# A change to a kernel

A Trainium2 kernel in Tile for eight cores. Each change is traced through the code before it is run; then its result is given, and at the end why.

## The inputs

The reference program's inputs, by name, type and shape, before any split over the cores:

~~~text
x: bfloat16 [32, 128, 64, 64]
L0_conv_kernels: bfloat16 [4, 128, 128, 3, 3]
L0_conv_fc_w: bfloat16 [4, 128]
L0_conv_fc_b: bfloat16 [4]
L1_attn_w_down: bfloat16 [16, 128]
L1_attn_b_down: bfloat16 [16]
L1_attn_in_proj_w: bfloat16 [48, 16]
L1_attn_in_proj_b: bfloat16 [48]
L1_attn_out_proj_w: bfloat16 [16, 16]
L1_attn_out_proj_b: bfloat16 [16]
L1_attn_w_up: bfloat16 [128, 16]
L1_attn_b_up: bfloat16 [128]
L1_attn_gate: bfloat16 [1]
L1_attn_ln_gamma: bfloat16 [128]
L1_attn_ln_beta: bfloat16 [128]
L1_ffn_W: bfloat16 [128, 128]
L1_ffn_V: bfloat16 [128, 128]
L1_ffn_gamma: bfloat16 [128]
L1_ffn_beta: bfloat16 [128]
~~~

## The kernel

This version passes the check below. Parts that the changes do not touch are left out, as marked.

~~~python
import numpy as np
import ml_dtypes
from concourse import mybir, bass
from concourse.libnrt import (
    PhysicalAddress,
    get_dma_mask_from_physical,
    logical_to_physical_core_id,
)
F32 = mybir.dt.float32
BF = mybir.dt.bfloat16
ACTF = mybir.ActivationFunctionType
ALU = mybir.AluOpType
NB, T = 4, 4096
WARM = 6
L = 32
NC_ = T // L
def input_shard_spec():
    return {"x": (("core_a", "core_b", "hbm"), None, None, None)}
def _consts():
    p = np.arange(128)
# ... lines 21 to 52 stand in the diff
    pm = ((p[:, None] // 16) % 2 == np.arange(2)[None, :]).astype(np.float64)
    cf = np.concatenate([ga, rm, pm], axis=1).astype(np.float32)
    return cb, cf
class K:
    pass
def kernel(tc, ins, outs):
    nc = tc.nc
    out = outs[0]
    V, S, G, PE = nc.vector, nc.scalar, nc.gpsimd, nc.tensor
    cbn, cfn = _consts()
    cbd = nc.inline_tensor(cbn, name="cbn")
# ... lines 64 to 69 stand in the diff
    def mm(o, l, r, start=True, stop=True, **kw):
        return PE.matmul(o, lhsT=l, rhs=r, start=start, stop=stop, **kw)
    with tc.sbuf_pool(name="cst", bufs=1) as cp, tc.sbuf_pool(name="big", bufs=1) as bp:
        xt = [bp.tile([128, T + 8], BF, name=f"xt{b}") for b in range(NB)]
        Z = bp.tile([128, NB * (32 + T) + 8], BF, name="Z")
        for q in range(4):
            nc.sync.dma_start(
                out=xt[0][:, 1024 * q : 1024 * q + 1024],
                in_=ins["x"][0].rearrange("c h w -> c (h w)")[:, 1024 * q : 1024 * q + 1024],
            )
        cb = cp.tile([128, cbn.shape[1]], BF, name="cb")
        cf = cp.tile([128, cfn.shape[1]], F32, name="cf")
# ... lines 82 to 94 stand in the diff
            (q or nc.sync).dma_start(out=t[:], in_=src)
            return t
        kern = cp.tile([128, 4, 1152], BF, name="kern")
        with nc.allow_non_contiguous_dma(reason="tiny weights"):
            fcw = load("fcw", [128, 4], ins["L0_conv_fc_w"].rearrange("k c -> c k"))
            fcb = load("fcb", [128, 4], ins["L0_conv_fc_b"][:].unsqueeze(0).to_broadcast([128, 4]))
            nc.sync.dma_start(out=kern[:], in_=ins["L0_conv_kernels"].rearrange("k o i a b -> o k (i a b)"))
            wdn = load("wdn", [16, 128], ins["L1_attn_w_down"][:, :])
            bdn = load("bdn", [128, 16], ins["L1_attn_b_down"][:].unsqueeze(0).to_broadcast([128, 16]))
            ipw = ins["L1_attn_in_proj_w"]
            qk4 = cp.tile([4, 2, 4, 16], BF, name="qk4")
# ... lines 106 to 111 left out
            nc.sync.dma_start(out=xt[1][:, 0:T], in_=ins["x"][1].rearrange("c h w -> c (h w)"))
# ... lines 113 to 115 left out
            opb = load("opb", [16, 1], ins["L1_attn_out_proj_b"][:].unsqueeze(1))
            bup = load("bup", [128, 1], ins["L1_attn_b_up"][:].unsqueeze(1))
            gat = load("gat", [128, 1], ins["L1_attn_gate"][:].unsqueeze(0).to_broadcast([128, 1]))
            lng = load("lng", [128, 1], ins["L1_attn_ln_gamma"][:].unsqueeze(1))
            lnb = load("lnb", [128, 1], ins["L1_attn_ln_beta"][:].unsqueeze(1))
            bng = load("bng", [128, 1], ins["L1_ffn_gamma"][:].unsqueeze(1))
            bnb = load("bnb", [128, 1], ins["L1_ffn_beta"][:].unsqueeze(1))
        ffw = load("ffw", [128, 128], ins["L1_ffn_W"][:, :])
        ffv = load("ffv", [128, 128], ins["L1_ffn_V"][:, :])
        for b in range(2, NB):
            nc.sync.dma_start(out=xt[b][:, 0:T], in_=ins["x"][b].rearrange("c h w -> c (h w)"))
        S.preload_act_table_set("natural_log_exp_and_others")
        WA = cp.tile([128, 17], BF, name="WA")
# ... lines 129 to 135 stand in the diff
        sg = cp.tile([128, 1], F32, name="sg")
        shalf = cp.tile([128, 1], F32, name="shalf")
        epsc = cp.tile([128, 1], F32, name="epsc")
        V.memset(epsc[:], 1e-5)
        zrow = cp.tile([64, 16], BF, name="zrow")
        V.memset(zrow[:], 0.0)
        for b in range(NB):
            G.dma_start(out=xbd[b][4096:4160, :], in_=zrow[:])
        zs = cp.tile([1, 512], BF, name="zs")
# ... lines 145 to 150 stand in the diff
        for b in range(NB):
            V.memset(xt[b][:, T : T + 8], 0.0)
        from contextlib import ExitStack
        with ExitStack() as st:
            wk = st.enter_context(tc.sbuf_pool(name="wk", bufs=2))
# ... lines 156 to 166 stand in the diff
            VTs = [wk1.tile([128, 8, 144], BF, name=f"VT{i}") for i in range(NV)]
            VRs = [wk1.tile([128, 8, 32], BF, name=f"VR{i}") for i in range(NV)]
            for t_ in gps:
                G.memset(t_[:, 0:68], 0.0)
                G.memset(t_[:, 66 : 66 * 66].rearrange("p (h w) -> p h w", w=66)[:, :, 0:2], 0.0)
# ... lines 172 to 178 stand in the diff
                p = psM.tile([128, 512], F32, name="pm")
                mm(p[:, 0:16], wdn[:], ident[0:16, 0:16])
                V.tensor_copy(wdT[:], p[:, 0:16])
                p = psM.tile([128, 512], F32, name="pm")
                mm(p[:, 0:16], cen, wdT[:])
                V.tensor_copy(WA[:, 0:16], p[:, 0:16])
                V.tensor_copy(WA[:, 16:17], onec)
                qkR = wk1.tile([4, 2, 4, 8, 16], BF, name="qkR")
                for s_ in range(2):
                    for h in range(4):
                        V.tensor_copy(qkR[:, s_, h], qk4[:, s_, h].unsqueeze(1).to_broadcast([4, 8, 16]))
                for h in range(4):
                    p = psM.tile([128, 512], F32, name="pm")
                    mm(
                        p[:, 0:128],
                        qkR[:, 1, h].rearrange("p a b -> p (a b)"),
                        qkR[:, 0, h].rearrange("p a b -> p (a b)"),
                    )
                    V.scalar_tensor_tensor(MBD[:, h, :], p[:, 0:128], 0.5, bdm, ALU.mult, ALU.mult)
# ... lines 198 to 210 stand in the diff
                S.activation(sg[:], gat[:], ACTF.Exp, scale=-1.0)
                V.tensor_scalar(sg[:], sg[:], 1.0, None, ALU.add)
                V.reciprocal(sg[:], sg[:])
                V.tensor_scalar(shalf[:], sg[:], 0.5, None, ALU.mult)
                wupTP = wk1.tile([16, 128], BF, name="wupTP")
                p = psM.tile([128, 512], F32, name="pm")
                mm(p[0:16, 0:128], wupn[:], cen)
                V.tensor_copy(wupTP[:], p[0:16, 0:128])
                opx = wk1.tile([16, 4, 32], BF, name="opx")
                V.memset(opx[:], 0.0)
                V.tensor_copy(opx[:, :, 0:16], opw[:].unsqueeze(1).to_broadcast([16, 4, 16]))
                p = psM.tile([128, 512], F32, name="pm")
                mm(p[0:16, 0:1], opwT[:], ip16b(wk1, V, ipb))
                ovec = wk1.tile([16, 1], BF, name="ovec")
                V.tensor_tensor(ovec[:], p[0:16, 0:1], opb[:], ALU.add)
                V.tensor_copy(opx[:, :, 16:17], ovec[:].unsqueeze(1).to_broadcast([16, 4, 1]))
                bupx = wk1.tile([128, 4, 32], BF, name="bupx")
                V.memset(bupx[:], 0.0)
                V.tensor_copy(bupx[:, :, 16:17], bup[:].unsqueeze(1).to_broadcast([128, 4, 1]))
                p = psM.tile([128, 512], F32, name="pm")
                mm(p[:, 0:128], opx[:].rearrange("p a b -> p (a b)"), wupTP[:], True, False)
# ... lines 232 to 240 stand in the diff
                V.tensor_copy(wT[:], p[:, 0:128])
                p = psM.tile([128, 512], F32, name="pm")
                mm(p[:, 0:128], cen, wT[:])
                V.tensor_copy(wtT[:], p[:, 0:128])
                p = psM.tile([128, 512], F32, name="pm")
                mm(p[:, 0:128], wT[:], cen)
                V.tensor_copy(wt[:], p[:, 0:128])
                p = psM.tile([128, 512], F32, name="pm")
                mm(p[:, 0:128], ffv[:], ident)
                V.tensor_copy(vT[:], p[:, 0:128])
            CV = {}
            def conv_stats(b):
                x_ = xt[b]
                stt = wk.tile([128, 8, 6], F32, name="gst")
# ... lines 255 to 257 left out
            def conv_prep(b):
                x_ = xt[b]
                stt = CV[b]
                mv = wk3.tile([128, 2], F32, name="mv")
                V.bn_aggr(mv[:], stt[:])
                mq = wk.tile([128, 2], F32, name="mq")
                V.tensor_copy(mq[:, 0:1], mv[:, 0:1])
                V.scalar_tensor_tensor(mq[:, 1:2], mv[:, 0:1], mv[:, 0:1], mv[:, 1:2], ALU.mult, ALU.add)
                p = psM.tile([128, 512], F32, name="pm")
# ... lines 267 to 278 left out
                for q in range(4):
                    eng = V if b == 0 else G
                    eng.tensor_scalar(
                        gv[:, 16 * q : 16 * q + 16], xv[:, 16 * q : 16 * q + 16],
                        sm[:, 2:3], sm[:, 6:7], ALU.mult, ALU.add,
                    )
                CV[b] = (g_, sm, mv, gs)
            def conv_prep2(b):
                g_, sm, mv, gs = CV[b]
                V.tensor_scalar(sm[:, 3:4], mv[:, 0:1], gs[:, 0:1], sm[:, 2:3], ALU.subtract, ALU.mult)
                pb = wk.tile([128, 128], BF, name="pb")
                V.tensor_scalar(pb[:], sm[:, 3:4].to_broadcast([128, 128]), 1.0, None, ALU.mult)
                p = psM.tile([128, 512], F32, name="pm")
                mm(p[:, 4:8], pb[:], fcw[:])
                cz = wk.tile([128, 12], F32, name="cz")
                V.tensor_tensor(cz[:, 0:4], p[:, 4:8], fcb[:], ALU.add)
                S.activation(cz[:, 4:8], cz[:, 0:4], ACTF.Exp, scale=-1.0)
                V.tensor_scalar(cz[:, 4:8], cz[:, 4:8], 1.0, None, ALU.add)
                V.reciprocal(cz[:, 4:8], cz[:, 4:8])
                V.tensor_reduce(sm[:, 4:5], cz[:, 4:8], mybir.AxisListType.X, ALU.max)
                V.tensor_scalar(cz[:, 4:8], cz[:, 4:8], sm[:, 4:5], None, ALU.subtract)
                S.activation(cz[:, 8:12], cz[:, 4:8], ACTF.Exp)
                V.tensor_reduce(sm[:, 5:6], cz[:, 8:12], mybir.AxisListType.X, ALU.add)
                V.reciprocal(sm[:, 5:6], sm[:, 5:6])
                V.tensor_scalar(cz[:, 8:12], cz[:, 8:12], sm[:, 5:6], None, ALU.mult)
                ck = wk.tile([128, 4, 128], BF, name="ck")
                for k in range(4):
                    V.tensor_scalar(ck[:, k, :], ident, cz[:, 8 + k : 9 + k], None, ALU.mult)
                CV[b] = (g_, ck)
            def conv_prep3(b):
                g_, ck = CV[b]
                wd = wk.tile([128, 9, 128], BF, name="wd")
                kv = kern[:].rearrange("p k (i t) -> p k i t", t=9)
                for grp in ((0, 4), (4, 8), (8, 9)):
                    p = psM.tile([128, 512], F32, name="pm")
                    for ti, tap in enumerate(range(*grp)):
                        for k in range(4):
                            mm(p[:, 128 * ti : 128 * ti + 128], kv[:, k, :, tap], ck[:, k, :], k == 0, k == 3)
# ... lines 317 to 319 left out
            def conv_blk(b, blk):
                x_ = xt[b]
# ... lines 322 to 330 left out
                        tap == 0, tap == 8,
                    )
                V.tensor_tensor(x_[:, 512 * blk : 512 * blk + 512], p[:], x_[:, 512 * blk : 512 * blk + 512], ALU.add)
            def batch_tiles(b, o):
                o.fp = wk.tile([128, 1008], BF, name="fp")
                o.fe = wk.tile([128, 1008], BF, name="fe")
                o.fo = wk.tile([128, 1008], BF, name="fo")
                o.fpr = wk.tile([128, 7, 8, 16], BF, name="fpr")
                o.A = wk.tile([128, 32, 18], F32, name="A")
                o.sb = SBS[b % 2]
                o.ot, o.kv, o.es, o.vs, o.ln, o.sq = {}, {}, {}, {}, {}, {}
            def ln1_sq(b, o, k0, k1):
                x_ = xt[b]
                n = k1 - k0
                sq = wk.tile([128, 1280], BF, name="sq")
                for i in range(0, n, 5):
                    m = min(5, n - i)
                    xs = x_[:, 128 * (k0 + i) : 128 * (k0 + i + m)]
                    G.tensor_tensor(sq[:, 128 * i : 128 * (i + m)], xs, xs, ALU.mult)
                o.sq[k0] = sq
            def ln1_mm(b, o, k0, k1):
                x_ = xt[b]
                n = k1 - k0
                sq = o.sq[k0]
                p = psM.tile([128, 512], F32, name="pm")
                for i in range(n):
                    tk = 128 * (k0 + i)
                    mm(p[:, 18 * i : 18 * i + 17], x_[:, tk : tk + 128], WA[:])
                    mm(p[:, 18 * i + 17 : 18 * i + 18], sq[:, 128 * i : 128 * i + 128], onec)
                V.tensor_copy(o.A[:, k0:k1].rearrange("p i c -> p (i c)"), p[:, 0 : 18 * n])
            def ln1_fin(b, o):
                A = o.A
                vr = wk.tile([128, 32], F32, name="vr")
                V.tensor_tensor(vr[:], A[:, :, 16], A[:, :, 16], ALU.mult)
                V.tensor_tensor(vr[:], A[:, :, 17], vr[:], ALU.subtract)
                lv = wk.tile([128, 32], F32, name="lv")
# ... lines 367 to 383 stand in the diff
                        nc.sync.dma_start(
                            out=o.fp[32 * r + 16 * par : 32 * r + 16 * par + 16, :].rearrange("p (m d) -> p m d", d=16),
                            in_=xbd[b][t0 : t0 + 1008, :].rearrange("(m j) d -> j m d", j=16),
                        )
                for r in range(4):
                    for par in range(2):
                        t0 = 1008 * r + 72 * par
# ... lines 391 to 396 stand in the diff
                    V.tensor_scalar(o.fe[:, cs], o.fp[:, cs], pm[:, 0:1], None, ALU.mult)
                    V.tensor_scalar(o.fo[:, cs], o.fp[:, cs], pm[:, 1:2], None, ALU.mult)
                    G.tensor_copy(
                        o.fpr[:, w0 : w0 + nw],
                        o.fp[:, cs].rearrange("p (w c) -> p w c", c=144)[:, :, 128:144].unsqueeze(2).to_broadcast([128, nw, 8, 16]),
                    )
            ROUNDS = [[(0, 0), (0, 1), (1, 0)], [(1, 1), (2, 0), (2, 1)], [(3, 0), (3, 1), None]]
            cnt = [0]
            def kv_step(b, o, w):
                c0 = 144 * w
                vi = cnt[0] % NV
                cnt[0] += 1
                VT, VR = VTs[vi], VRs[vi]
                fp = o.fp
                pg = psM.tile([128, 512], F32, name="pm")
                for h in range(4):
                    mm(pg[:, 128 * h : 128 * h + 128], MBD[:, h, :], fp[:, c0 : c0 + 128])
                Gs = wk3.tile([128, 4, 128], BF, name="Gs")
                if cnt[0] % 2:
                    V.tensor_copy(Gs[:].rearrange("p a b -> p (a b)"), pg[:])
                else:
                    S.copy(Gs[:].rearrange("p a b -> p (a b)"), pg[:])
# ... lines 419 to 433 stand in the diff
                    ee[:, 0, :, 1:5].unsqueeze(3).to_broadcast([128, 8, 4, 4]), ALU.mult,
                )
                V.tensor_tensor(
                    VR[:, :, 0:16].rearrange("p s (h c) -> p s h c", c=4),
                    pvv[:, 1, :, 0:16].rearrange("p s (h c) -> p s h c", c=4),
# ... lines 439 to 491 stand in the diff
                OTs = wk.tile([128, 2, 144], BF, name="OTs")
                V.tensor_tensor(OTs[:], po[:, 0:288].rearrange("p (q c) -> p q c", q=2), o.sb[:, :, c0 : c0 + 144], ALU.mult)
                pd = psM.tile([128, 512], F32, name="pm")
                OTf = OTs[:].rearrange("p q c -> p (q c)")
                mm(pd[:, 0:288], dsel, OTf)
                o.pd = (pd, OTf)
            def ot_b(b, o, w):
                pd, OTf = o.pd
                ld = wk.tile([128, 288], F32, name="ld")
                S.activation(ld[:], pd[:, 0:288], ACTF.Ln)
                RB = wk.tile([128, 288], BF, name="RB")
                S.activation(RB[:], ld[:], ACTF.Exp, scale=-1.0)
                OT = (wk if w == 0 else wk4).tile([128, 2, 144], BF, name="OT0" if w == 0 else "OT")
                V.tensor_tensor(OT[:].rearrange("p q c -> p (q c)"), OTf, RB[:], ALU.mult)
                if w == 0:
                    V.tensor_scalar(OT[0:32, 0, 0:72], OT[0:32, 0, 0:72], 2.0, None, ALU.mult)
                if w == 6:
                    V.tensor_scalar(OT[96:128, 0, 72:144], OT[96:128, 0, 72:144], 2.0, None, ALU.mult)
                o.ot[w] = OT
# ... lines 511 to 514 left out
            def up_blk(b, o, w):
                g, k0 = w // 2, 2 * (w % 2)
                if k0 == 0:
                    o.vs[g] = wk.tile([128, 5, 4, 72], BF, name="vs")
                vs = o.vs[g]
# ... lines 520 to 539 stand in the diff
                        elif w < 6:
# ... lines 541 to 551 stand in the diff
                return nk, nr, 72 * nr
            def ln_b(b, o, g):
                nk, nr, n = gdim(g)
                vf = o.vs[g][:].rearrange("p k r c -> p (k r c)")
                sq = wk.tile([128, 1224], BF, name="sq2")
# ... lines 557 to 574 stand in the diff
                )
                o.ln[g] = rb
            def ln_c(b, o, g):
                x_ = xt[b]
                nk, nr, n = gdim(g)
                vs = o.vs[g]
                vf = vs[:].rearrange("p k r c -> p (k r c)")
                rb = o.ln[g]
                V.tensor_tensor(vf[:, 0:n], vf[:, 0:n], rb[:, 0:n], ALU.mult)
                V.tensor_scalar(vf[:, 0:n], vf[:, 0:n], lng[:, 0:1], lnb[:, 0:1], ALU.mult, ALU.add)
                sq = wk.tile([128, 5, 4, 72], BF, name="sq3")
                xg = gview(x_, 0, g)
                for k in range(0, nk, 2):
                    G.tensor_tensor(xg[:, k : k + 2], xg[:, k : k + 2], vs[:, k : k + 2], ALU.add)
                if g == 0:
                    G.tensor_tensor(x_[:, 0:72], x_[:, 0:72], vs[:, 4, 0, :], ALU.add)
                for k in range(0, nk, 2):
                    G.tensor_tensor(sq[:, k : k + 2], xg[:, k : k + 2], xg[:, k : k + 2], ALU.mult)
                if g == 0:
                    G.tensor_tensor(sq[:, 4, 0, :], x_[:, 0:72], x_[:, 0:72], ALU.mult)
                o.ln[g] = sq
            def ln_d(b, o, g):
                x_ = xt[b]
                nk, nr, n = gdim(g)
                sqf = o.ln[g][:].rearrange("p k r c -> p (k r c)")
                xg = gview(x_, 0, g)
# ... lines 601 to 617 stand in the diff
                    out=rf[:, 0:n], in_=r3d[b][g].rearrange("k p -> (k p)").unsqueeze(0)[:, 0:n].to_broadcast([128, n])
                )
                o.ln[g] = rb
            def ln_e(b, o, g):
                x_ = xt[b]
                nk, nr, n = gdim(g)
                rb = o.ln[g]
                z0 = (32 + T) * b + 32
                zg = gview(Z, z0, g)
                V.tensor_tensor(zg, gview(x_, 0, g), rb[:, 0:nk], ALU.mult)
                if g == 0:
                    V.tensor_tensor(Z[:, z0 : z0 + 72], x_[:, 0:72], rb[:, 4, 0, :], ALU.mult)
                for k in range(nk):
                    p = psM.tile([128, 512], F32, name="pm")
                    mm(p[:, 0:288], wtT[:], zg[:, k], True, True)
                    ncol = 288
                    if g == 0 and k == 0:
                        mm(p[:, 288:360], wtT[:], Z[:, z0 : z0 + 72], True, True, skip_group_check=True)
# ... lines 636 to 639 left out
                if g == 3:
                    mb_ = wk.tile([128, 2], F32, name="mvb")
# ... lines 642 to 669 left out
            for b in range(1, NB):
                n0 = 7 * (b - 1)
                for w, l in (PL1 if b == 1 else PL).items():
                    for it in l:
# ... lines 674 to 682 left out
                        elif it == "f":
                            at(n0 + w, ln1_fin, b, ob[b])
                        else:
                            at(n0 + w, ln1_sq if it[0] == "q" else ln1_mm, b, ob[b], *CH[int(it[1])])
            for b in range(NB):
# ... lines 688 to 696 left out
            order = {f: i for i, f in enumerate((ln_e, ln_d, ln_c, up_blk, ln_b))}
            kv_step(0, ob[0], 0)
            NS = 7 * NB
            for n in range(NS + 6):
                cur = (n // 7, ob[n // 7], n % 7) if n < NS else None
                prv = ((n - 1) // 7, ob[(n - 1) // 7], (n - 1) % 7) if 0 < n <= NS else None
                nxt = ((n + 1) // 7, ob[(n + 1) // 7], (n + 1) % 7) if n + 1 < NS else None
# ... lines 704 to 722 stand in the diff
        mine = cp.tile([128, 2], F32, name="mine")
        V.tensor_reduce(mine[:], mbs[:].rearrange("p b f -> p f b"), mybir.AxisListType.X, ALU.add)
        every = cp.tile([128, 8, 2], F32, name="every")
        with tc.collective(replica_groups=[list(range(8))], shared_outs=[every[:]], sems=1) as cc:
            (recv,) = cc.sems
            inc = cc.remote_dma_broadcast_einops(every[:], mine[:], remote_sem=recv, repeat="R p f -> S p R f")
            cc.wait_inc(recv, inc, acquire=[every[:]])
        tot = cp.tile([128, 2], F32, name="tot")
        V.tensor_reduce(tot[:], every[:].rearrange("p r f -> p f r"), mybir.AxisListType.X, ALU.add)
        V.tensor_scalar(tot[:], tot[:], 1.0 / 32, None, ALU.mult)
        bnv = cp.tile([128, 4], F32, name="bnv")
        V.tensor_scalar(bnv[:, 0:1], tot[:, 0:1], tot[:, 0:1], -1.0, ALU.mult, ALU.mult)
        V.tensor_tensor(bnv[:, 0:1], bnv[:, 0:1], tot[:, 1:2], ALU.add)
        S.activation(bnv[:, 1:2], bnv[:, 0:1], ACTF.Ln, bias=epsc[:, 0:1])
        S.activation(bnv[:, 1:2], bnv[:, 1:2], ACTF.Exp, scale=-0.5)
        V.tensor_tensor(bnv[:, 1:2], bnv[:, 1:2], bng[:], ALU.mult)
        V.tensor_scalar(bnv[:, 2:3], tot[:, 0:1], bnv[:, 1:2], -1.0, ALU.mult, ALU.mult)
        V.tensor_tensor(bnv[:, 2:3], bnv[:, 2:3], bnb[:], ALU.add)
        wsb = cp.tile([128, 128], BF, name="wsb")
        V.tensor_scalar(wsb[:], wt[:], bnv[:, 1:2], None, ALU.mult)
        wsT = cp.tile([128, 128], BF, name="wsT")
        with tc.sbuf_pool(name="yp", bufs=1) as yp, tc.sbuf_pool(name="yw", bufs=2) as yw, tc.psum_pool(
            name="psY", bufs=2
        ) as psY:
# ... lines 747 to 775 left out
            with tc.collective(replica_groups=[list(range(8))], shared_outs=[rx[:, :, :, :]], sems=NB) as cc:
                for arm in tc.SwitchCoreId([mybir.EngineType.Pool, mybir.EngineType.SP], n=128):
# ... lines 778 to 781 left out
                    if rank != 0:
                        mask = get_dma_mask_from_physical(arm.pa.phys, dst)
                        for b in range(NB):
                            cc.remote_dma(
                                out_ap=rx[rank, b], in_ap=xt[b][:, 0:T], remote_sem=cc.sems[b],
# ... lines 787 to 806 left out
~~~

## The check

Each version is built for the chip and then run in the instruction-level simulator with its race detector on. The run must end, and the outputs must be finite and agree with the reference within bounds. A version can fail by a data race, a semaphore race, a deadlock, NaN or inf, wrong values, a read of memory that it has not written, or a refusal by the build. The simulator fills memory that was never written with NaN and refuses most reads of bytes that still belong to an earlier tile. Tile gives a tile its slot at its first write; tiles of one tag take their slots in the order in which the code first writes them, while other ready work may be reordered; a deadlock over slots is found when the kernel is built. The race detector takes semaphore waits and drains, with what follows from them, as order. Queue order serves between TensorE's matmuls and transposes, except in the row-tile case below; on another engine it does not order a compute instruction's write after an earlier compute instruction's read, whatever the distance. It also counts as data races, when nothing orders them, two engines on one PSUM bank and 32-partition quadrant, reads included; two matmuls from different row tiles of one tiling mode into one bank and quadrant; and two Pool instructions in which different Q7 cores both read or both write the same 16 partitions, the cores being counted from each operand's start partition. A wait on an engine's compute instruction covers its earlier compute instructions. Most reads of SBUF or PSUM bytes last written under another tensor's name are refused, padding included.

## Change 1, to the kernel above

~~~diff
--- before.py
+++ after.py
@@ -21,32 +21,33 @@
     ident = np.eye(128)
     cen = np.eye(128) - 1.0 / 128
     bdm = (p[:, None] // 16 == p[None, :] // 16).astype(np.float64)
-    ej = np.zeros((128, 63))
-    ej[:, 31] = 1.0 / 128
-    sj = np.zeros((128, 64))
+    onec = np.full((128, 1), 1.0 / 128)
+    s4 = np.zeros((128, 5))
     for r in range(4):
-        sj[32 * r + 16, 28 + r] = 1.0
-    s0 = np.zeros((128, 32))
-    s0[16, 16] = 0.5
+        s4[32 * r + 16, r] = 1.0
+    s4[16, 4] = 0.5
     par, h = p // 64, (p // 16) % 4
-    hs5 = (0, 0, 1, 2, 3)
-    remm = np.zeros((128, 4, 2, 5))
-    for c in range(5):
+    hs6 = (0, 0, 1, 2, 3, 0)
+    remm = np.zeros((128, 4, 2, 6))
+    for c in range(6):
         for q in range(2):
-            remm[:, :, q, c] = ((par == q) & (h == hs5[c]))[:, None]
-    wvm = np.zeros((128, 4, 2, 21))
+            remm[:, :, q, c] = ((par == q) & (h == hs6[c]))[:, None]
+    wvm = np.zeros((128, 4, 2, 22))
     for r in range(4):
         for q in range(2):
             wvm[:, r, q, :] = ((p // 32 == r) & ((p % 32) // 16 == q))[:, None]
-    hm = np.zeros((128, 5))
-    for c in range(5):
-        hm[:16, c] = 0.5 * (p[:16] // 4 == hs5[c])
+    hm = np.zeros((128, 6))
+    for c in range(6):
+        hm[:16, c] = 0.5 * (p[:16] // 4 == hs6[c])
     dsel = np.zeros((128, 128))
     for r in range(4):
         for j in range(32):
             dsel[32 * r + 17 + (j // 4 if j < 16 else 0), 32 * r + j] = 1
+    mr = np.zeros((128, 128))
+    for r in range(4):
+        mr[32 * r + 21] = -0.5
     cb = np.concatenate(
-        [ident, cen, bdm, ej, remm.reshape(128, 40), wvm.reshape(128, 168), hm, dsel, sj, s0], axis=1
+        [ident, cen, bdm, onec, s4, remm.reshape(128, 48), wvm.reshape(128, 176), hm, dsel, mr], axis=1
     ).astype(ml_dtypes.bfloat16)
     ga = (p[:, None] // 4 == p[None, :] // 4) * 0.25
     rm = (p[:, None] // 32 == np.arange(4)[None, :]).astype(np.float64)
@@ -64,6 +65,7 @@
     cfd = nc.inline_tensor(cfn, name="cfn")
     xbd = [nc.dram_tensor(f"xbd{b}", [4160, 16], BF) for b in range(NB)]
     sgd = [nc.dram_tensor(f"sgd{b}", [1, 4608], BF) for b in range(NB)]
+    mnd = [nc.dram_tensor(f"mnd{b}", [1, 4608], BF) for b in range(NB)]
     r2d = [nc.dram_tensor(f"r2d{b}", [4, 17, 72], BF) for b in range(NB)]
     r3d = [nc.dram_tensor(f"r3d{b}", [4, 17, 72], BF) for b in range(NB)]
     rx = nc.dram_tensor("rx", [8, NB, 128, T], BF)
@@ -82,13 +84,9 @@
         nc.sync.dma_start(out=cb[:], in_=cbd[:, :])
         nc.sync.dma_start(out=cf[:], in_=cfd[:, :])
         ident, cen, bdm = cb[:, 0:128], cb[:, 128:256], cb[:, 256:384]
-        ej = cb[:, 384:447]
-        onec = cb[:, 384 + 31 : 384 + 32]
-        remm = cb[:, 447:487]
-        wvm = cb[:, 487:655]
-        hm = cb[:, 655:660]
-        dsel = cb[:, 660:788]
-        sj, s0 = cb[:, 788:852], cb[:, 852:884]
+        onec, s4 = cb[:, 384:385], cb[:, 385:390]
+        remm, wvm, hm = cb[:, 390:438], cb[:, 438:614], cb[:, 614:620]
+        dsel, mr = cb[:, 620:748], cb[:, 748:876]
         ga, rm, pm = cf[:, 0:128], cf[:, 128:132], cf[:, 132:134]
         def load(name, shape, src, q=None):
             t = cp.tile(shape, BF, name=name)
@@ -129,7 +127,7 @@
         WUPr = cp.tile([128, 4, 128], BF, name="WUPr")
         WTL = cp.tile([128, 128], BF, name="WTL")
         MBD = cp.tile([128, 4, 128], BF, name="MBD")
-        WV = cp.tile([128, 8, 21], BF, name="WV")
+        WV = cp.tile([128, 8, 22], BF, name="WV")
         wtT = cp.tile([128, 128], BF, name="wtT")
         wt = cp.tile([128, 128], F32, name="wt")
         vT = cp.tile([128, 128], BF, name="vT")
@@ -145,6 +143,7 @@
         V.memset(zs[:], 1.0)
         for b in range(NB):
             G.dma_start(out=sgd[b][:, 4096:4608], in_=zs[:])
+            G.dma_start(out=mnd[b][:, 4096:4608], in_=zs[:])
         V.memset(Z[:, 0 : NB * (32 + T)].rearrange("p (b t) -> p b t", b=NB)[:, :, 0:32], 0.0)
         bnst = cp.tile([128, NB, 14, 6], F32, name="bnst")
         mbs = cp.tile([128, NB, 2], F32, name="mbs")
@@ -156,11 +155,10 @@
             wk1 = st.enter_context(tc.sbuf_pool(name="wk1", bufs=1))
             wk4 = st.enter_context(tc.sbuf_pool(name="wk4", bufs=4))
             wk3 = st.enter_context(tc.sbuf_pool(name="wk3", bufs=3))
-            ep = st.enter_context(tc.sbuf_pool(name="ep", bufs=6))
+            ep = st.enter_context(tc.sbuf_pool(name="ep", bufs=5))
             pc = st.enter_context(tc.psum_pool(name="pc", bufs=1))
-            psS = st.enter_context(tc.psum_pool(name="psS", bufs=2))
-            psO = st.enter_context(tc.psum_pool(name="psO", bufs=1))
-            psM = st.enter_context(tc.psum_pool(name="psM", bufs=2))
+            psS = st.enter_context(tc.psum_pool(name="psS", bufs=1))
+            psM = st.enter_context(tc.psum_pool(name="psM", bufs=3))
             NV = 3
             gps = [wk1.tile([128, 66 * 66 + 4], BF, name=f"gp{i}") for i in range(2)]
             SBS = [wk1.tile([128, 2, 1008], BF, name=f"SB{i}") for i in range(2)]
@@ -172,7 +170,9 @@
                 G.memset(t_[:, 66 * 65 : 66 * 66 + 4], 0.0)
             for t_ in SBS:
                 G.memset(t_[:], 1.0)
-            for t_ in VTs + VRs:
+            GRs = [wk1.tile([128, 192], BF, name=f"GR{i}") for i in range(NV)]
+            R2s = [wk1.tile([72, 128], BF, name=f"R2{i}") for i in range(4)]
+            for t_ in VTs + VRs + GRs + R2s:
                 G.memset(t_[:], 0.0)
             def weights_a():
                 wdT = wk1.tile([128, 16], BF, name="wdT")
@@ -198,13 +198,13 @@
                 ipR = wk1.tile([16, 2, 8, 16], BF, name="ipR")
                 for s_ in range(2):
                     V.tensor_copy(ipR[:, s_], ip16[:, 1 + s_].unsqueeze(1).to_broadcast([16, 8, 16]))
-                bq = wk1.tile([16, 5], BF, name="bq")
+                bq = wk1.tile([16, 6], BF, name="bq")
                 V.tensor_scalar(bq[:], hm[0:16, :], ipb[:, 0:1], None, ALU.mult)
                 p = psM.tile([128, 512], F32, name="pm")
                 mm(p[:, 0:16], ipR[:, 1].rearrange("p a b -> p (a b)"), ident[0:16, 0:16])
-                mm(p[:, 16:21], ipR[:, 0].rearrange("p a b -> p (a b)"), bq[:])
+                mm(p[:, 16:22], ipR[:, 0].rearrange("p a b -> p (a b)"), bq[:])
                 V.tensor_tensor(
-                    WV[:], p[:, 0:21].unsqueeze(1).to_broadcast([128, 8, 21]),
+                    WV[:], p[:, 0:22].unsqueeze(1).to_broadcast([128, 8, 22]),
                     wvm.rearrange("p (a b) -> p a b", a=8), ALU.mult,
                 )
             def weights_b():
@@ -232,9 +232,12 @@
                 mm(p[:, 0:128], bupx[:].rearrange("p a b -> p (a b)"), cen, False, True)
                 for r in range(4):
                     V.tensor_scalar(WUPr[:, r, :], p[:, 0:128], shalf[:, 0:1], rm[:, r : r + 1], ALU.mult, ALU.mult)
+                    V.scalar_tensor_tensor(WUPr[:, r, :], mr, rm[:, r : r + 1], WUPr[:, r, :], ALU.mult, ALU.add)
                 p = psM.tile([128, 512], F32, name="pm")
                 mm(p[:, 0:128], bupx[:].rearrange("p a b -> p (a b)"), cen)
                 V.tensor_scalar(WTL[:], p[:, 0:128], sg[:, 0:1], rm[:, 3:4], ALU.mult, ALU.mult)
+                V.scalar_tensor_tensor(WTL[:], mr, rm[:, 3:4], WTL[:], ALU.mult, ALU.add)
+                V.scalar_tensor_tensor(WTL[:], mr, rm[:, 3:4], WTL[:], ALU.mult, ALU.add)
                 wT = wk1.tile([128, 128], BF, name="wT")
                 p = psM.tile([128, 512], F32, name="pm")
                 mm(p[:, 0:128], ffw[:], ident)
@@ -367,17 +370,19 @@
                 S.activation(lv[:], vr[:], ACTF.Ln, bias=epsc[:, 0:1])
                 rho = wk.tile([128, 32], F32, name="rho")
                 S.activation(rho[:], lv[:], ACTF.Exp, scale=-0.5)
-                sig = wk.tile([128, 32], BF, name="sig")
-                S.activation(sig[:], lv[:], ACTF.Exp, scale=0.5)
+                sig = wk.tile([128, 64], BF, name="sig")
+                S.activation(sig[:, 0:32], lv[:], ACTF.Exp, scale=0.5)
                 XB = wk.tile([128, 32, 16], BF, name="XB")
                 V.tensor_tensor(A[:, :, 0:16], A[:, :, 0:16], rho[:].unsqueeze(2).to_broadcast([128, 32, 16]), ALU.mult)
                 V.tensor_tensor(XB[:], A[:, :, 0:16], bdn[:].unsqueeze(1).to_broadcast([128, 32, 16]), ALU.add)
                 nc.sync.dma_start(out=xbd[b][0:4096, :].rearrange("(k p) d -> p k d", p=128), in_=XB[:])
-                p = psM.tile([128, 512], F32, name="pm")
-                mm(p[0:32, 0:128], sig[:], ident)
-                sgt = wk.tile([32, 128], BF, name="sgt")
-                V.tensor_copy(sgt[:], p[0:32, 0:128])
-                nc.sync.dma_start(out=sgd[b][0, 0:4096].rearrange("(k p) -> k p", p=128), in_=sgt[:])
+                V.tensor_copy(sig[:, 32:64], A[:, :, 16])
+                p = psM.tile([128, 512], F32, name="pm")
+                mm(p[0:64, 0:128], sig[:], ident)
+                sgt = wk.tile([64, 128], BF, name="sgt")
+                V.tensor_copy(sgt[:], p[0:64, 0:128])
+                nc.sync.dma_start(out=sgd[b][0, 0:4096].rearrange("(k p) -> k p", p=128), in_=sgt[0:32])
+                nc.sync.dma_start(out=mnd[b][0, 0:4096].rearrange("(k p) -> k p", p=128), in_=sgt[32:64])
                 for r in range(4):
                     for par in range(2):
                         t0 = 1008 * r + 72 * par
@@ -391,6 +396,11 @@
                         nc.sync.dma_start(
                             out=o.sb[32 * r : 32 * r + 17, par, :], in_=sgd[b][:, t0 : t0 + 1008].to_broadcast([17, 1008])
                         )
+                for par in range(2):
+                    nc.sync.dma_start(
+                        out=o.sb[21:128:32, par, :],
+                        in_=mnd[b][0, 72 * par : 72 * par + 4032].rearrange("(r c) -> r c", c=1008),
+                    )
                 for h in range(2):
                     cs = slice(0, 576) if h == 0 else slice(576, 1008)
                     w0, nw = (0, 4) if h == 0 else (4, 3)
@@ -419,15 +429,15 @@
                 pv = psM.tile([128, 512], F32, name="pm")
                 wvf = WV[:].rearrange("p a b -> p (a b)")
                 for h in range(4):
-                    mm(pv[:, 336 + 16 * h : 352 + 16 * h], MBD[:, h, :], fp[:, c0 + 128 : c0 + 144])
-                mm(pv[:, 0:168], fp[:, c0 : c0 + 128], wvf)
-                mm(pv[:, 168:336], o.fpr[:, w].rearrange("p a b -> p (a b)"), wvf)
-                GsR = wk3.tile([128, 64], BF, name="GsR")
-                V.tensor_copy(GsR[:], pv[:, 336:400])
-                pvv = pv[:, 0:336].rearrange("p (m s c) -> p m s c", m=2, c=21)
-                ee = wk3.tile([128, 2, 8, 5], BF, name="ee")
-                S.activation(ee[:].rearrange("p m s c -> p (m s) c"), pv[:, 0:336].rearrange("p (a c) -> p a c", c=21)[:, :, 16:21], ACTF.Exp)
-                V.tensor_tensor(VR[:, :, 16:21], ee[:, 1], remm.rearrange("p (s c) -> p s c", c=5), ALU.mult)
+                    mm(pv[:, 352 + 16 * h : 368 + 16 * h], MBD[:, h, :], fp[:, c0 + 128 : c0 + 144])
+                mm(pv[:, 0:176], fp[:, c0 : c0 + 128], wvf)
+                mm(pv[:, 176:352], o.fpr[:, w].rearrange("p a b -> p (a b)"), wvf)
+                GsR = GRs[vi]
+                V.tensor_copy(GsR[:, 64:128], pv[:, 352:416])
+                pvv = pv[:, 0:352].rearrange("p (m s c) -> p m s c", m=2, c=22)
+                ee = wk3.tile([128, 2, 8, 6], BF, name="ee")
+                S.activation(ee[:].rearrange("p m s c -> p (m s) c"), pv[:, 0:352].rearrange("p (a c) -> p a c", c=22)[:, :, 16:22], ACTF.Exp)
+                V.tensor_tensor(VR[:, :, 16:22], ee[:, 1], remm.rearrange("p (s c) -> p s c", c=6), ALU.mult)
                 V.tensor_tensor(
                     VT[:].rearrange("p s (h c) -> p s h c", c=36)[:, :, :, 0:4],
                     pvv[:, 0, :, 0:16].rearrange("p s (h c) -> p s h c", c=4),
@@ -439,53 +449,47 @@
                     VR[:, :, 17:21].unsqueeze(3).to_broadcast([128, 8, 4, 4]), ALU.mult,
                 )
                 V.tensor_copy(VT[:, :, 17:117:33], ee[:, 0, :, 1:5])
-                V.tensor_copy(VT[:, :, 16], ee[:, 0, :, 0])
+                V.tensor_copy(VT[:, :, 16:22:5], ee[:, 0, :, 0:6:5])
                 o.kv[w] = (Gs, GsR, VT, VR)
             def s_round(b, o, w, rd):
                 c0 = 144 * w
                 Gs, GsR, VT, VR = o.kv[w]
                 fe, fo = o.fe, o.fo
-                items = ROUNDS[rd]
-                if 1:
-                    es = []
-                    for half in range(2):
-                        ps = psS.tile([128, 2, 512], F32, name="ps")
-                        for k, it in enumerate(items):
-                            for i in range(2):
-                                r = 2 * half + i
+                ps = psS.tile([128, 4, 512], F32, name="ps")
+                for k, it in enumerate(ROUNDS[rd]):
+                    if it is not None:
+                        h, par = it
+                        f = fo if par else fe
+                        for r in range(4):
+                            rs = slice(32 * r, 32 * r + 32)
+                            mv_ = f[rs, c0 : c0 + 144].rearrange("p (t d) -> p d t", d=16)
+                            mm(ps[:, r, 144 * k : 144 * k + 144], Gs[rs, h, :], mv_)
+                    else:
+                        for par in range(2):
+                            f = fo if par else fe
+                            for r in range(4):
                                 rs = slice(32 * r, 32 * r + 32)
-                                me = fe[rs, c0 : c0 + 144].rearrange("p (t d) -> p d t", d=16)
-                                mo = fo[rs, c0 : c0 + 144].rearrange("p (t d) -> p d t", d=16)
-                                if it is not None:
-                                    h, par = it
-                                    mm(ps[:, i, 144 * k : 144 * k + 144], Gs[rs, h, :], mo if par else me)
-                                else:
-                                    lw = GsR[rs, :]
-                                    mm(ps[0:64, i, 144 * k : 144 * k + 144], lw, me)
-                                    mm(ps[64:128, i, 144 * k : 144 * k + 144], lw, mo)
-                        e = ep.tile([128, 2, 432], BF, name="e")
-                        S.activation(e[:], ps[:, :, 0:432], ACTF.Exp)
-                        es.append(e)
-                o.es[w, rd] = es
-            def av_round(b, o, w, rd):
+                                mv_ = f[rs, c0 : c0 + 144].rearrange("p (t d) -> p d t", d=16)
+                                mm(ps[:, r, 144 * k : 144 * k + 144], GsR[rs, 64 - 64 * par : 192 - 64 * par], mv_, par == 0, par == 1)
+                e = ep.tile([128, 4, 432], BF, name="e")
+                S.activation(e[:], ps[:, :, 0:432], ACTF.Exp)
+                o.es[w, rd] = e
+            def av_all(b, o, w):
                 Gs, GsR, VT, VR = o.kv[w]
-                items = ROUNDS[rd]
-                es = o.es.pop((w, rd))
-                if rd == 0:
-                    o.po = psO.tile([128, 512], F32, name="po")
-                po = o.po
-                if 1:
+                o.po = po = psM.tile([128, 512], F32, name="pm")
+                for rd, items in enumerate(ROUNDS):
+                    e = o.es.pop((w, rd))
                     for k, it in enumerate(items):
-                        for r in range(4):
-                            o_ = po[32 * r : 32 * r + 32, :]
-                            ev = es[r // 2][:, r % 2, 144 * k : 144 * k + 144]
-                            first = rd == 0 and k == 0
-                            if it is not None:
-                                h, par = it
-                                mm(o_[:, 144 * par : 144 * par + 144], VT[:, 2 * r + par, 32 * h : 32 * h + 32], ev, first, False, skip_group_check=True)
-                            else:
-                                for par in range(2):
-                                    mm(o_[:, 144 * par : 144 * par + 144], VR[:, 2 * r + par, :], ev, False, par == 1, skip_group_check=True)
+                        for par in range(2):
+                            if it is not None and it[1] != par:
+                                continue
+                            for r in range(4):
+                                ev = e[:, r, 144 * k : 144 * k + 144]
+                                wt_ = VR[:, 2 * r + par, :] if it is None else VT[:, 2 * r + par, 32 * it[0] : 32 * it[0] + 32]
+                                mm(
+                                    po[32 * r : 32 * r + 32, 144 * par : 144 * par + 144], wt_, ev,
+                                    rd == 0 and k == 0, it is None and par == 1, skip_group_check=True,
+                                )
             def ot_a(b, o, w):
                 c0 = 144 * w
                 po = o.po
@@ -520,20 +524,17 @@
                 ot = o.ot[w]
                 xg = gview(xt[b], 0, g)
                 for q in range(2):
-                    pm = psM.tile([128, 512], F32, name="pm")
+                    pu = psM.tile([128, 512], F32, name="pm")
                     ext = w == 0 and q == 0
-                    mm(pm[:, 0:288], cen, xg[:, k0 + q], True, False, skip_group_check=True)
                     if ext:
-                        mm(pm[:, 288:360], cen, xt[b][:, 0:72], False, False, skip_group_check=True)
-                        mm(pm[:, 288:360], WUPr[:, 0, :], ot[:, 0, 0:72], False, False, skip_group_check=True)
+                        mm(pu[:, 288:360], WUPr[:, 0, :], ot[:, 0, 0:72], True, True, skip_group_check=True)
                     for r in range(4):
-                        pr = pm[:, 72 * r : 72 * r + 72]
-                        last = r == 3
-                        if w == 6 and last:
+                        pr = pu[:, 72 * r : 72 * r + 72]
+                        if w == 6 and r == 3:
                             if q == 0:
-                                mm(pr, WUPr[:, r, :], ot[:, 0, 72:144], False, True, skip_group_check=True)
+                                mm(pr, WUPr[:, r, :], ot[:, 0, 72:144], True, True, skip_group_check=True)
                             else:
-                                mm(pr, WTL[:], ot[:, 1, 72:144], False, True, skip_group_check=True)
+                                mm(pr, WTL[:], ot[:, 1, 72:144], True, True, skip_group_check=True)
                             continue
                         if q == 0:
                             re, ev = r, ot[:, 0, 72:144]
@@ -541,11 +542,11 @@
                             re, ev = r, o.ot[w + 1][:, 0, 0:72]
                         else:
                             re, ev = r + 1, o.ot[0][:, 0, 0:72]
-                        mm(pr, WUPr[:, re, :], ev, False, False, skip_group_check=True)
-                        mm(pr, WUPr[:, r, :], ot[:, 1, 72 * q : 72 * q + 72], False, last, skip_group_check=True)
-                    V.tensor_copy(vs[:, k0 + q].rearrange("p r c -> p (r c)"), pm[:, 0:288])
+                        mm(pr, WUPr[:, re, :], ev, True, False, skip_group_check=True)
+                        mm(pr, WUPr[:, r, :], ot[:, 1, 72 * q : 72 * q + 72], False, True, skip_group_check=True)
+                    V.tensor_tensor(vs[:, k0 + q], pu[:, 0:288].rearrange("p (r c) -> p r c", c=72), xg[:, k0 + q], ALU.add)
                     if ext:
-                        V.tensor_copy(vs[:, 4, 0, :], pm[:, 288:360])
+                        V.tensor_tensor(vs[:, 4, 0, :], pu[:, 288:360], xt[b][:, 0:72], ALU.add)
             def gdim(g):
                 nk = 2 if g == 3 else 4
                 nr = 17 if g == 0 else 4 * nk
@@ -557,18 +558,22 @@
                 V.tensor_tensor(sq[:, 0:n], vf[:, 0:n], vf[:, 0:n], ALU.mult)
                 p = psM.tile([128, 512], F32, name="pm")
                 for k in range(nk):
-                    mm(p[0:32, 72:144], sj[:, 28 - 4 * k : 60 - 4 * k], o.ot[2 * g + k // 2][:, 1, 72 * (k % 2) : 72 * (k % 2) + 72], k == 0, False, skip_group_check=True)
+                    mm(p[0:72, 32 + 4 * k : 36 + 4 * k], o.ot[2 * g + k // 2][:, 1, 72 * (k % 2) : 72 * (k % 2) + 72], s4[:, 0:4])
                 if g == 0:
-                    mm(p[0:32, 72:144], s0, o.ot[0][:, 0, 0:72], False, False, skip_group_check=True)
+                    mm(p[0:72, 48:49], o.ot[0][:, 0, 0:72], s4[:, 4:5])
                 for k in range(nr):
-                    mm(p[0:32, 0:72], ej[:, 31 - k : 63 - k], sq[:, 72 * k : 72 * k + 72], False, k == nr - 1, skip_group_check=True)
-                e1 = wk.tile([32, 72], F32, name="e1")
-                S.activation(e1[0:nr], p[0:nr, 72:144], ACTF.Square, scale=float(np.sqrt(1e-5)))
-                V.tensor_tensor(e1[0:nr], p[0:nr, 0:72], e1[0:nr], ALU.add)
-                S.activation(e1[0:nr], e1[0:nr], ACTF.Ln)
-                r2 = wk.tile([32, 72], BF, name="r2")
-                S.activation(r2[0:nr], e1[0:nr], ACTF.Exp, scale=-0.5)
-                nc.sync.dma_start(out=r2d[b][g, 0:nr, :], in_=r2[0:nr])
+                    mm(p[0:72, k : k + 1], sq[:, 72 * k : 72 * k + 72], onec)
+                e1 = wk.tile([72, 17], F32, name="e1")
+                S.activation(e1[:, 0:nr], p[0:72, 32 : 32 + nr], ACTF.Square, scale=float(np.sqrt(1e-5)))
+                V.tensor_tensor(e1[:, 0:nr], p[0:72, 0:nr], e1[:, 0:nr], ALU.add)
+                S.activation(e1[:, 0:nr], e1[:, 0:nr], ACTF.Ln)
+                r2 = R2s[g % 2]
+                S.activation(r2[:, 0:nr], e1[:, 0:nr], ACTF.Exp, scale=-0.5)
+                p = psM.tile([128, 512], F32, name="pm")
+                mm(p[:, 0:72], r2[:], ident[0:72, 0:72])
+                rr = wk.tile([32, 72], BF, name="rr")
+                V.tensor_copy(rr[0:nr], p[0:nr, 0:72])
+                nc.sync.dma_start(out=r2d[b][g, 0:nr, :], in_=rr[0:nr])
                 rb = wk.tile([128, 1224], BF, name="rb")
                 nc.sync.dma_start(
                     out=rb[:, 0:n], in_=r2d[b][g].rearrange("k p -> (k p)").unsqueeze(0)[:, 0:n].to_broadcast([128, n])
@@ -601,17 +606,21 @@
                 p = psM.tile([128, 512], F32, name="pm")
                 for k in range(nr):
                     xr = xg[:, k // 4, k % 4, :] if k < 4 * nk else x_[:, 0:72]
-                    mm(p[0:32, 0:72], ej[:, 31 - k : 63 - k], xr, k == 0, False, skip_group_check=True)
+                    mm(p[0:72, k : k + 1], xr, onec)
                 for k in range(nr):
-                    mm(p[0:32, 72:144], ej[:, 31 - k : 63 - k], sqf[:, 72 * k : 72 * k + 72], False, k == nr - 1, skip_group_check=True)
-                e2 = wk.tile([32, 144], F32, name="e2")
-                V.tensor_copy(e2[0:nr], p[0:nr, 0:144])
-                V.tensor_tensor(e2[0:nr, 0:72], e2[0:nr, 0:72], e2[0:nr, 0:72], ALU.mult)
-                V.tensor_tensor(e2[0:nr, 0:72], e2[0:nr, 72:144], e2[0:nr, 0:72], ALU.subtract)
-                S.activation(e2[0:nr, 0:72], e2[0:nr, 0:72], ACTF.Ln, bias=epsc[0:nr, 0:1])
-                r3 = wk.tile([32, 72], BF, name="r3")
-                S.activation(r3[0:nr], e2[0:nr, 0:72], ACTF.Exp, scale=-0.5)
-                nc.sync.dma_start(out=r3d[b][g, 0:nr, :], in_=r3[0:nr])
+                    mm(p[0:72, 32 + k : 33 + k], sqf[:, 72 * k : 72 * k + 72], onec)
+                e2 = wk.tile([72, 2, 17], F32, name="e2")
+                V.tensor_copy(e2[:, 0, 0:nr], p[0:72, 0:nr])
+                V.tensor_tensor(e2[:, 0, 0:nr], e2[:, 0, 0:nr], e2[:, 0, 0:nr], ALU.mult)
+                V.tensor_tensor(e2[:, 0, 0:nr], p[0:72, 32 : 32 + nr], e2[:, 0, 0:nr], ALU.subtract)
+                S.activation(e2[:, 1, 0:nr], e2[:, 0, 0:nr], ACTF.Ln, bias=epsc[0:72, 0:1])
+                r3 = R2s[2 + g % 2]
+                S.activation(r3[:, 0:nr], e2[:, 1, 0:nr], ACTF.Exp, scale=-0.5)
+                p = psM.tile([128, 512], F32, name="pm")
+                mm(p[:, 0:72], r3[:], ident[0:72, 0:72])
+                rr = wk.tile([32, 72], BF, name="rr")
+                V.tensor_copy(rr[0:nr], p[0:nr, 0:72])
+                nc.sync.dma_start(out=r3d[b][g, 0:nr, :], in_=rr[0:nr])
                 rb = wk.tile([128, 5, 4, 72], BF, name="rb3")
                 rf = rb[:].rearrange("p k r c -> p (k r c)")
                 nc.sync.dma_start(
@@ -704,19 +713,16 @@
                 if cur:
                     s_round(*cur, 0)
                 if prv:
-                    av_round(*prv, 2)
+                    av_all(*prv)
                     ot_a(*prv)
                 if cur:
                     s_round(*cur, 1)
                 if prv:
                     ot_b(*prv)
-                if cur:
-                    av_round(*cur, 0)
                 if nxt:
                     kv_step(*nxt)
                 if cur:
                     s_round(*cur, 2)
-                    av_round(*cur, 1)
                 for f, a in sorted(bg.pop(n, []), key=lambda t: order.get(t[0], 9)):
                     f(*a)
             assert not bg
~~~

### Trace

1. Hunks in order.
- Constants: `onec`, `s4`, six-wide `hs6`/`remm`/`hm`, 22-wide `wvm`, new `mr`. `cb` goes from 884 to 128·3+1+5+48+176+6+128+128 = 876 columns.
- `mnd` in DRAM; new `cb` slices; `WV` to [128,8,22]; padding DMA into `mnd`.
- Pools: `ep` 6 to 5, `psS` 2 to 1, `psO` removed, `psM` 2 to 3. New `GRs` (3) and `R2s` (4) in `wk1`, zeroed by Pool.
- `bq` gets six columns; `mr` is added into `WUPr` and `WTL`.
- `ln1_fin`: `sig` [128,64], `sgt` [64,128], rows 21, 53, 85, 117 of `o.sb`.
- `kv_step`: 176-column halves, `GRs`, `VT` column 21.
- `s_round`: one four-bank `ps`, one `e` [128,4,432]. `av_all` replaces `av_round`.
- `up_blk`: no `cen` matmul, residual added on VectorE. `ln_b`/`ln_d`: transposed statistics and a transpose back.
- Schedule: `av_all(*prv)` after `s_round(*cur, 0)`.

2. Slices of `cb`: `onec` 384, `s4` 385:390, `remm` 390:438, `wvm` 438:614, `hm` 614:620, `dsel` 620:748, `mr` 748:876. They match the concatenation.

3. PSUM banks: `ps` is 4·512·4 = 8192 B, four banks, times one; `psM` has three; `pc` was one before (old: 1 + 2·2 + 1 + 2 = 8, if `pc` holds one bank). New: 1+4+3 = 8. This fits as before.

4. SBUF: `e` grows from 2·432·2 = 1728 to 3456 B, so `ep` goes from 10368 to 17280 B. Does it fit? The Trainium skill gives about 208 KiB per partition usable after the descriptor scratch, 212992 B. `bufs` slots are held per tag, and a tile with few partitions reserves its bytes on all of them.
- `big`: 4·8208 + 16520·2 = 32832 + 33040 = 65872.
- `cst`, printed tiles: `kern` 9216, `cb` 1752, `cf` 536, `ffw`+`ffv` 512, `wdn` 256, `qk4` 256, `bdn` 32, `WA` 34, `WUPr` 1024, `WTL` 256, `MBD` 1024, `WV` 352, `wtT` 256, `wt` 512, `vT` 256, `zs` 1024, `bnst` 1344, `mbs` 32, `zrow` 32. That is 18706, without the tiny ones and the late `wsb`, `wsT`.
- `wk`, per buffer: `gst` 192, `pb` 256, `cz` 48, `ck` 1024, `wd` 2304, `fp`/`fe`/`fo` 6048, `fpr` 1792, `A` 2304, `sq` 2560, `vr`/`lv`/`rho` 384, `sig` 128, `XB` 1024, `sgt` 256, `OTs` 576, `ld` 1152, `RB` 576, `OT0` 576, `vs` 2880, `sq2` 2448, `e1` 68, `rr` 144, `rb` 2448, `sq3` 2880, `e2` 136, `rb3` 2880. The sum is 35084; two buffers are 70168.
- `wk1`: `gp` 17440, `SB` 8064, `VT` 6912, `VR` 1536, `GR` 3·384 = 1152, `R2` 4·256 = 1024, `qkR` 2048, `ipR` 512, `wdT` 32, `wupTP`, `opx`, `bupx`, `wT` 1024. The sum is 39744.
- `wk3`: `Gs` 1024, `ee` 192, `mv` 8, times three: 3672. `wk4`: 576·4 = 2304. `ep`: 17280.
- Total: 65872+18706+70168+39744+3672+2304+17280 = 217746 B. This is 4754 B above 212992, a floor that omits the unprinted tiles.

5. The same count on the passing code must come out below the limit. `ep` is 6912 less; `GR`/`R2` are 2176 less; `GsR` and the smaller `ee` make `wk3` 4·72 = 288 more (128 − 32 = 96, times three; the factor in this line is three). `wk` drops `e1` 68, `rr` 144, `e2` 136, `sig` 128 and holds 288+144+576+144+64 = 1216, so 1480 more. `cst` is equal (+16 −16). Total: 217746 − 6912 − 2176 + 288 + 1480 = 210426 B, 2566 B under the limit. The passing code fits; the change adds 7320 B. All these pools are open together under `with ExitStack() as st:` inside `cst` and `big`, so no two share space. `yp` and `yw` open after and do not count. Each `name` must be its own tag, since `load` creates many live tiles through one variable `t` with `bufs=1`.

6. `s_round` on PSUM: row tile r writes `ps[:, r, ...]`, a bank each, so two row tiles never meet in one bank. For `None`, `GsR[rs, 64:192]` puts data on outputs 0–63 and zeros on 64–127, `GsR[rs, 0:128]` the reverse; `par == 0` starts, `par == 1` adds. Columns 0:64 and 128:192 come from `G.memset`. Closed.

7. `av_all`: the start flag falls on (0,0) for each of four output quadrants; it clears the bank's bits there, so the par 1 columns are overwritten at first and then accumulate. Closed.

8. Slots of `e`: three of the previous window plus `s_round(*cur, 0)` make four before `av_all(*prv)` frees three. Five suffice. For `psM`, `po` ends at `OTs` and `pd` at `ot_b`, leaving slots for the work between. Closed.

9. Row 21: `VT` column 21 and column 17 carry the same head-0 sum, `dsel` divides row 21 by row 17, and `o.sb` row 21 holds the mean. `WUPr` gives −0.5 from each of two terms; a lone term has doubled `OT` or a double `mr` in `WTL`. The residual becomes x − mean. `mnd` is read to 72+4032 = 4104, and 4096:4608 is filled from `zs`. Values hold.

10. `ln_b`: columns 32..48 for g = 0, with `s4[:, 4:5]` at 48; sums at 0..16. `R2s` columns beyond `nr` are zero or older finite values that reach only unread rows. `e2` reads one PSUM input per instruction. Closed.

11. Weighing: values, banks and slots hold on the printed lines. The only fault is space: larger `e` tiles with five buffers and seven persistent tiles take the floor about 4.6 KiB over what the skill gives as usable. The remaining doubt is the exact limit, which the skill states as approximate. The forecast is that the build refuses the kernel for lack of SBUF.

Verdict before the run: the build refuses it (chance of passing: 40 in 100).

### Result

The version was refused by the build.

~~~text
ValueError: Not enough space for pool "ep" with 16.875 kb per partition, max_allocated=0 in MemoryType.SB. There was 9.96875 kb per partition left
Pool allocated at kernel.py:177
~~~

## Trying a fix

Steps 4, 5 and 11 found this fault. Pool "ep" asks 16.875 kb, its five `e` buffers of 3456 B (17280 B), and 9.96875 kb (10208 B) are left. A repair must free 7072 B; a fourth slot already covers the peak of step 8, and function-local tiles need one buffer.

~~~diff
--- before.py
+++ after.py
@@ -156,5 +156,5 @@
             wk4 = st.enter_context(tc.sbuf_pool(name="wk4", bufs=4))
             wk3 = st.enter_context(tc.sbuf_pool(name="wk3", bufs=3))
-            ep = st.enter_context(tc.sbuf_pool(name="ep", bufs=5))
+            ep = st.enter_context(tc.sbuf_pool(name="ep", bufs=4))
             pc = st.enter_context(tc.psum_pool(name="pc", bufs=1))
             psS = st.enter_context(tc.psum_pool(name="psS", bufs=1))
@@ -373,5 +373,5 @@
                 sig = wk.tile([128, 64], BF, name="sig")
                 S.activation(sig[:, 0:32], lv[:], ACTF.Exp, scale=0.5)
-                XB = wk.tile([128, 32, 16], BF, name="XB")
+                XB = wk1.tile([128, 32, 16], BF, name="XB")
                 V.tensor_tensor(A[:, :, 0:16], A[:, :, 0:16], rho[:].unsqueeze(2).to_broadcast([128, 32, 16]), ALU.mult)
                 V.tensor_tensor(XB[:], A[:, :, 0:16], bdn[:].unsqueeze(1).to_broadcast([128, 32, 16]), ALU.add)
@@ -502,5 +502,5 @@
             def ot_b(b, o, w):
                 pd, OTf = o.pd
-                ld = wk.tile([128, 288], F32, name="ld")
+                ld = wk1.tile([128, 288], F32, name="ld")
                 S.activation(ld[:], pd[:, 0:288], ACTF.Ln)
                 RB = wk.tile([128, 288], BF, name="RB")
@@ -555,5 +555,5 @@
                 nk, nr, n = gdim(g)
                 vf = o.vs[g][:].rearrange("p k r c -> p (k r c)")
-                sq = wk.tile([128, 1224], BF, name="sq2")
+                sq = wk1.tile([128, 1224], BF, name="sq2")
                 V.tensor_tensor(sq[:, 0:n], vf[:, 0:n], vf[:, 0:n], ALU.mult)
                 p = psM.tile([128, 512], F32, name="pm")
~~~

One `e` slot gives 3456 B; single buffers for `sq2`, `XB` and `ld` give 2448, 1024 and 1152 B before padding. The 8080 B before padding exceed 7072 B by 1008 B. Four `e` tiles are live at most, because `av_all(*prv)` frees three before `s_round(*cur, 1)`. The moved tiles are used only inside the call that writes them, so no slot cycle arises. The remaining risk is a value, race or PSUM fault that the refusal hid. Chance of passing: 77 in 100.

The patched version passed the check.

The run confirms that the freed 8080 B, before padding, suffice, that four `e` slots build without a slot deadlock, and that values and order hold; it was not run on a chip. The patch cures the overrun with the four-bank rounds kept. It gives up the fifth `e` slot and the double buffering of `XB`, `sq2` and `ld`. No hunk was tested alone. `RB` and `sgt` are function-local too and could be moved likewise.

## Why change 1 failed

A pool takes its buffers times its tile bytes on every partition, beside every pool still open; the Trainium skill's SBUF page gives the per-partition size. `big`, `cst`, `wk`, `wk1`, `wk4` and `wk3` stay open when `ep` is allocated, so nothing overlaps. Before the change, six `[128, 2, 432]` buffers took 10368 B, and the kernel fitted with only about 0.25 KiB spare.

On a chip. The build refuses this version, so no program exists and nothing reaches a chip.

The trace in hindsight. The forecast was right. Steps 4 and 5 decided it: the listed tiles recount to 217746 B, a floor over 212992 B, and the growth of 7320 B recounts too. Step 5's "2566 B under the limit" is false as the slack of the passing kernel: it omits the unprinted tiles. The 7072 B shortfall against 7320 B of growth leaves about 0.25 KiB before padding. Step 11's "about 4.6 KiB over" holds as a floor only; the full shortfall is 6.90625 KiB. The result shows this version over the limit, but it does not give the limit itself. Step 3 rested on the unseen use of `pc`. The values and banks of the later steps are borne out by the patched version, which keeps those lines.

To carry over. When a change enlarges a tile in a multi-buffered pool or adds persistent tiles, sum buffers times bytes over every pool open at once, and set the growth against the slack the passing kernel had.
